# A change to a kernel

A Trainium2 kernel in Tile for eight cores. Each change is traced through the code before it is run; then its result is given, and at the end why.

## The inputs

From the reference program:

~~~python
kernel_name = 'mk_seq_preln_d1_jaxref_r4_f7f46e'
_drawn_inputs = setup_float32
def setup_float32(seed: int=0):
    np.random.seed(seed)
    _w = jnp.asarray
    def _L0_attn_setup():
        import jax, jax.numpy as jnp
        import numpy as np
        B, S, D, N = (16, 512, 256, 16)
        key = jax.random.key(0)
        ks = jax.random.split(key, 8)
        sc = lambda d: 1.0 / np.sqrt(d)
        return {'x': jax.random.normal(ks[0], (B, S, D), jnp.float32), 'WA': jax.random.normal(ks[1], (N, D), jnp.float32) * sc(D), 'WB': jax.random.normal(ks[2], (N, D), jnp.float32) * sc(D), 'WC': jax.random.normal(ks[3], (D, N), jnp.float32) * sc(N), 'WD': jax.random.normal(ks[4], (D, D), jnp.float32) * sc(D), 'bD': jax.random.normal(ks[5], (D,), jnp.float32) * 0.01, 'Wg': jax.random.normal(ks[6], (D, D), jnp.float32) * sc(D), 'bg': jax.random.normal(ks[7], (D,), jnp.float32) * 0.01}
    _L0_attn_in = _L0_attn_setup()
    def _L0_ffn_setup():
        import jax, jax.numpy as jnp
        import numpy as np
        B, S, H = (2, 512, 256)
        E, K, F_EXP, F_SHARED = (16, 2, 128, 256)
        key = jax.random.key(0)
        ks = jax.random.split(key, 9)
        sc = 1.0 / np.sqrt(H)
        scf = 1.0 / np.sqrt(F_EXP)
        scfs = 1.0 / np.sqrt(F_SHARED)
        return {'x': jax.random.normal(ks[0], (B, S, H), dtype=jnp.float32), 'router_w': jax.random.normal(ks[1], (H, E), dtype=jnp.float32) * sc, 'gate_w': jax.random.normal(ks[2], (E, H, F_EXP), dtype=jnp.float32) * sc, 'up_w': jax.random.normal(ks[3], (E, H, F_EXP), dtype=jnp.float32) * sc, 'down_w': jax.random.normal(ks[4], (E, F_EXP, H), dtype=jnp.float32) * scf, 'shared_gate_w': jax.random.normal(ks[5], (H, F_SHARED), dtype=jnp.float32) * sc, 'shared_up_w': jax.random.normal(ks[6], (H, F_SHARED), dtype=jnp.float32) * sc, 'shared_down_w': jax.random.normal(ks[7], (F_SHARED, H), dtype=jnp.float32) * scfs}
    _L0_ffn_in = _L0_ffn_setup()
    _d = {'L0_attn_x': _L0_attn_in['x'], 'L0_attn_WA': _L0_attn_in['WA'], 'L0_attn_WB': _L0_attn_in['WB'], 'L0_attn_WC': _L0_attn_in['WC'], 'L0_attn_WD': _L0_attn_in['WD'], 'L0_attn_bD': _L0_attn_in['bD'], 'L0_attn_Wg': _L0_attn_in['Wg'], 'L0_attn_bg': _L0_attn_in['bg'], 'L0_ffn_router_w': _L0_ffn_in['router_w'], 'L0_ffn_gate_w': _L0_ffn_in['gate_w'], 'L0_ffn_up_w': _L0_ffn_in['up_w'], 'L0_ffn_down_w': _L0_ffn_in['down_w'], 'L0_ffn_shared_gate_w': _L0_ffn_in['shared_gate_w'], 'L0_ffn_shared_up_w': _L0_ffn_in['shared_up_w'], 'L0_ffn_shared_down_w': _L0_ffn_in['shared_down_w']}
    _x0 = _d['L0_attn_x']
    _d['L0_attn_x'] = jax.random.normal(jax.random.fold_in(jax.random.key(0), 1), (16, 512, 256), dtype=_x0.dtype)
    del _x0
    return _d
def setup_float32(seed=0):
    import zlib
    import numpy as np
    out = dict(_drawn_inputs(seed))
    spreads = {}
    factors = {'L0_attn_bD': 7.758, 'L0_attn_bg': 8.0}
    for name, (base, spread) in spreads.items():
        noise = np.random.default_rng([zlib.crc32(name.encode()), seed]).standard_normal(out[name].shape)
        drawn = base * np.exp(spread * noise) if base else spread * noise
        out[name] = jnp.asarray(drawn.astype(out[name].dtype))
    for name, factor in factors.items():
        out[name] = (out[name] * factor).astype(out[name].dtype)
    return out
def setup_inputs():
    return {k: jnp.asarray(v).astype(jnp.bfloat16) for k, v in setup_float32(0).items()}
~~~

## The kernel

This version passes the check below.

~~~python
import concourse.bass as bass
from concourse import mybir
from concourse.libnrt import PhysicalAddress
from concourse.replica_groups import logical_to_physical_core_id, get_dma_mask_from_physical
from concourse.masks import make_identity
BF = mybir.dt.bfloat16
F32 = mybir.dt.float32
I32 = mybir.dt.int32
U32 = mybir.dt.uint32
AF = mybir.ActivationFunctionType
OP = mybir.AluOpType
AX = mybir.AxisListType
ET = mybir.EngineType
E = 16
P = 128
TS = 112
NO = 1024 // (TS + 1)
NT = E + NO
NS = NT * TS
BIG = 8388608.0
CAPS = ((44, 72, 96, TS), (44, 72, TS, TS))
ND = 2
def input_shard_spec():
    return {"L0_attn_x": (("core_a", "core_b", "hbm"), None, None)}
def kernel(tc, ins, outs):
    nc = tc.nc
    out = outs[0]
    with (
        tc.sbuf_pool(name="const", bufs=1) as cp,
        tc.sbuf_pool(name="work", bufs=3) as wp,
        tc.sbuf_pool(name="half", bufs=2) as hp,
        tc.sbuf_pool(name="small", bufs=8) as sp,
        tc.sbuf_pool(name="xg", bufs=5) as xp,
    ):
        rx = cp.tile([P, 8, 2, 4, 256], BF, name="rx")
        osb = [cp.tile([P, 4, 256], BF, name=f"osb{h}") for h in range(2)]
        with tc.collective(replica_groups=[list(range(8))], shared_outs=[rx[:]], sems=6) as cc:
            sems = iter(cc.sems)
            def send(pieces):
                sent = [(next(sems), h, slice(j0, j0 + nj)) for h, j0, nj in pieces]
                for arm in tc.SwitchCoreId([ET.Pool], n=128):
                    rank = arm.logical % 8
                    if rank == 0:
                        if sent[0][0] is cc.sems[0]:
                            cc.wait_entry_barrier(synchronizes=[rx[:]])
                    else:
                        dst = PhysicalAddress.from_phys(
                            logical_to_physical_core_id(arm.logical - rank, arm.node_id_4), node_id=arm.node_id_4)
                        mask = get_dma_mask_from_physical(arm.pa.phys, dst.phys)
                        for sem, h, js in sent:
                            cc.remote_dma(rx[:, rank, h, js, :], osb[h][:, js, :], remote_sem=sem,
                                          pid=dst.pnc, routing_id=dst.rid, dma_engine_mask=mask)
                return sent
            def store(sent):
                ov = out[:, :, :].rearrange("(r h) (p j) d -> h r p j d", h=2, p=P)
                for sem, h, js in sent:
                    nc.scalar.dma_start(out=ov[h, 0][:, js, :], in_=osb[h][:, js, :])
                for arm in tc.SwitchCoreId([ET.Pool, ET.SP], n=128):
                    if arm.logical % 8 == 0:
                        inc = 0
                        for r in range(1, 8):
                            src = logical_to_physical_core_id(arm.logical + r, arm.node_id_4)
                            inc += bin(get_dma_mask_from_physical(src, arm.pa.phys)).count("1")
                        for sem, h, js in sent:
                            cc.wait_inc(sem, inc, acquire=[rx[:, :, h, js, :]])
                            nc.sync.dma_start(out=ov[h, 1:8][:, :, js, :].rearrange("r p j d -> p r j d"), in_=rx[:, 1:8, h, js, :])
            with (
                tc.psum_pool(name="psT", bufs=2) as pst,
                tc.psum_pool(name="psM", bufs=4) as psm,
                tc.psum_pool(name="psV", bufs=2) as psv,
            ):
                K(tc, nc, ins, cp, wp, hp, sp, xp, pst, psm, psv, osb, send, store).run()
class K:
    def __init__(self, tc, nc, ins, cp, wp, hp, sp, xp, pst, psm, psv, osb, send, store):
        self.__dict__.update(locals())
    def t(self, shape, dt=BF):
        return self.pst.tile(shape, dt, name="t")
    def m(self, shape, dt=F32):
        return self.psm.tile(shape, dt, name="m")
    def v(self, shape, dt=F32):
        return self.psv.tile(shape, dt, name="v")
    def run(self):
        self.setup()
        self.ln1(0)
        self.zx(0, (0, 1))
        self.scan(0)
        self.ln1(1)
        self.zx(0, (2, 3))
        self.scan(1)
        self.gate(0)
        self.rank(0)
        self.zx(1, range(4))
        self.gate(1)
        self.pt0 = self.v([P, TS, 4])
        self.fill(self.pt0)
        self.rank(1)
        self.route(1)
        self.dispatch(1, [c for c in range(8) if c % 4 >= ND])
        self.sel = [slice(e, e + 1) for e in range(E)]
        self.experts([(0, t) for t in range(0, E, 4)])
        self.first_blocks()
        self.shared_gu(0)
        self.route(0)
        self.gather(0)
        self.weights(0)
        self.shared_d(0)
        self.weights(1)
        self.experts([(1, t) for t in range(0, E, 4)])
        self.shared_gu(1)
        self.combine(0, (3,))
        self.overflow()
        self.gather(1, (0,))
        s0 = self.send([(0, 0, 2), (0, 2, 2)])
        self.gather(1, (1, 2, 3))
        self.shared_h(1)
        self.shared_d(1)
        for j in range(4):
            self.combine(1, (j,))
        s2 = self.send([(1, j, 1) for j in range(4)])
        self.store(s0 + s2)
    def setup(self):
        nc, cp, ins = self.nc, self.cp, self.ins
        V = nc.vector
        ident = self.ident = cp.tile([P, P], BF, name="ident")
        make_identity(nc, ident[:])
        mhalf = self.mhalf = cp.tile([P, 4], F32, name="mhalf")
        V.memset(mhalf[:], -0.5)
        warm = self.warm = cp.tile([P, 512], BF, name="warm")
        V.memset(warm[:], 0.0)
        pwm = self.m([P, 512])
        for i in range(9):
            nc.tensor.matmul(pwm[:], warm[:, 0:128], warm[:], start=True, stop=True)
        wab = cp.tile([48, 256], BF, name="wab")
        V.memset(wab[:], 0.0)
        wb = self.wb = cp.tile([P, 512], BF, name="wb")
        V.memset(wb[:], 0.0)
        wcT = self.wcT = cp.tile([P, 256], BF, name="wcT")
        V.memset(wcT[:], 0.0)
        self.hsx = []
        for b in range(2):
            h = cp.tile([P, 512], BF, name=f"hsx{b}")
            V.memset(h[:], 0.0)
            V.memset(h[0:1, :], 1.0)
            self.hsx.append(h)
        zt = self.zt = cp.tile([P, 1, 256], BF, name="zt")
        V.memset(zt[:], 0.0)
        dum = cp.tile([1, 1], F32, name="dum")
        nc.scalar.activation(out=dum[:], in_=mhalf[0:1, 0:1], func=AF.Silu)
        ones = self.ones = cp.tile([P, P], BF, name="ones")
        V.memset(ones[:], 1.0)
        tri = self.tri = cp.tile([P, P], BF, name="tri")
        nc.gpsimd.affine_select(out=tri[:], in_=ones[:], pattern=[[1, P]], compare_op=OP.is_gt, fill=0.0,
                                base=0, channel_multiplier=-1)
        ioi = cp.tile([P, 16], I32, name="ioi")
        nc.gpsimd.iota(ioi[:], pattern=[[1, 16]], base=0, channel_multiplier=0)
        iop = cp.tile([P, 1], I32, name="iop")
        nc.gpsimd.iota(iop[:], pattern=[[1, 1]], base=0, channel_multiplier=1)
        self.ioe = cp.tile([P, 16], F32, name="ioe")
        self.late = [V.tensor_copy(out=self.ioe[:], in_=ioi[:])]
        self.iopf = cp.tile([P, 1], F32, name="iopf")
        self.late.append(V.tensor_copy(out=self.iopf[:], in_=iop[:]))
        self.one17 = cp.tile([P, 17], F32, name="one17")
        V.memset(self.one17[:], 1.0)
        self.dse = cp.tile([P, 16], F32, name="dse")
        V.tensor_scalar(out=self.dse[:], in0=self.ioe[:], scalar1=-float(TS), scalar2=float((E - 1) * TS), op0=OP.mult, op1=OP.add)
        self.off = [cp.tile([P, 64], BF, name=f"off{b}") for b in range(2)]
        for b in range(2):
            for j in range(4):
                self.late.append(V.memset(self.off[b][:, 16 * j:16 * j + 16], ((TS - 1) / 2.0 - CAPS[b][j]) / P))
        io4i = cp.tile([P, 4 * TS], I32, name="io4i")
        nc.gpsimd.iota(io4i[:], pattern=[[1, TS], [0, 4]], base=1, channel_multiplier=0)
        self.io4 = cp.tile([P, 1, TS, 4], BF, name="io4")
        self.late.append(V.tensor_copy(out=self.io4[:, 0].rearrange("p s e -> p (s e)"), in_=io4i[:]))
        self.tq = []
        for b in range(2):
            tq = cp.tile([P, 17], F32, name=f"tq{b}")
            V.memset(tq[:, 0:1], 0.0)
            self.tq.append(tq)
        x = ins["L0_attn_x"]
        xt = self.xt = [cp.tile([P, 4, 256], BF, name=f"xt{b}") for b in range(2)]
        wgd = cp.tile([P, 4, 256], BF, name="wgd")
        wc = cp.tile([P, 2, 16], BF, name="wc")
        rw = self.rw = cp.tile([P, 2, 16], BF, name="rw")
        gw = self.gw = cp.tile([P, 2, E, 128], BF, name="gw")
        uw = self.uw = cp.tile([P, 2, E, 128], BF, name="uw")
        dw = self.dw = cp.tile([P, E, 256], BF, name="dw")
        sgw = self.sgw = cp.tile([P, 2, 2, 128], BF, name="sgw")
        suw = self.suw = cp.tile([P, 2, 2, 128], BF, name="suw")
        sdw = self.sdw = cp.tile([P, 2, 256], BF, name="sdw")
        S, A = nc.sync.dma_start, nc.scalar.dma_start
        for q in range(2):
            S(out=xt[0][:, 2 * q:2 * q + 2, :], in_=x[0].rearrange("(p j) d -> p j d", p=P)[:, 2 * q:2 * q + 2, :])
        S(out=xt[1][:], in_=x[1].rearrange("(p j) d -> p j d", p=P))
        A(out=wab[0:16, :], in_=ins["L0_attn_WA"][:, :])
        A(out=wab[32:48, :], in_=ins["L0_attn_WB"][:, :])
        A(out=wgd[:, 0:2, :], in_=ins["L0_attn_Wg"].rearrange("(c p) d -> p c d", p=P))
        S(out=wgd[:, 2:4, :], in_=ins["L0_attn_WD"].rearrange("(c p) d -> p c d", p=P))
        S(out=wc[:], in_=ins["L0_attn_WC"].rearrange("(c p) n -> p c n", p=P))
        S(out=wb[0:1, 0:256], in_=ins["L0_attn_bg"].rearrange("(a d) -> a d", a=1))
        S(out=wb[0:1, 256:512], in_=ins["L0_attn_bD"].rearrange("(a d) -> a d", a=1))
        S(out=rw[:], in_=ins["L0_ffn_router_w"].rearrange("(c p) e -> p c e", p=P))
        self.xs, self.ys = [], []
        for b in range(2):
            xs = nc.dram_tensor(f"xs{b}", [NS, 256], BF)
            self.xs.append(xs)
            self.ys.append(nc.dram_tensor(f"ys{b}", [NS, 256], BF))
        S(out=sgw[:], in_=ins["L0_ffn_shared_gate_w"].rearrange("(c p) (e f) -> p c e f", p=P, f=128))
        S(out=suw[:], in_=ins["L0_ffn_shared_up_w"].rearrange("(c p) (e f) -> p c e f", p=P, f=128))
        S(out=sdw[:], in_=ins["L0_ffn_shared_down_w"].rearrange("(e p) h -> p e h", p=P))
        for b in range(2):
            S(out=self.ys[b][E * TS:NS, :].rearrange("(p a) d -> p a d", p=TS), in_=zt[0:TS].broadcast_to([TS, NO, 256]))
            if b:
                S(out=self.xs[b][:, :].rearrange("(p a) d -> p a d", p=TS), in_=zt[0:TS].broadcast_to([TS, NT, 256]))
        for c in range(2):
            S(out=gw[:, c], in_=ins["L0_ffn_gate_w"].rearrange("e (c p) f -> c p e f", p=P)[c])
            S(out=uw[:, c], in_=ins["L0_ffn_up_w"].rearrange("e (c p) f -> c p e f", p=P)[c])
        S(out=dw[:], in_=ins["L0_ffn_down_w"].rearrange("e p h -> p e h"))
        wabT = self.wabT = cp.tile([P, 2, 48], BF, name="wabT")
        wgdT = self.wgdT = cp.tile([P, 2, 512], BF, name="wgdT")
        pa = self.m([P, 2, 48], BF)
        for k in range(2):
            nc.tensor.transpose(pa[:, k, :], wab[:, k * 128:(k + 1) * 128], ident[0:48, 0:48])
        self.late2 = [V.tensor_copy(out=wabT[:], in_=pa[:])]
        for k in range(2):
            pw = self.m([P, 512], BF)
            for q in range(4):
                nc.tensor.transpose(pw[:, q * 128:(q + 1) * 128], wgd[:, q, k * 128:(k + 1) * 128], ident[:])
            if k == 0:
                nc.scalar.copy(out=wgdT[:, k, :], in_=pw[:])
            else:
                self.late2.append(V.tensor_copy(out=wgdT[:, k, :], in_=pw[:]))
        pc = self.m([16, 256], BF)
        for q in range(2):
            nc.tensor.transpose(pc[:, q * 128:(q + 1) * 128], wc[:, q, :], ident[:])
        nc.scalar.copy(out=wcT[32:48, :], in_=pc[:])
        nc.scalar.mul(out=wb[32:48, 256:512], in_=pc[:], mul=-1.0)
        pr = self.m([P, 16])
        for k in range(2):
            nc.tensor.matmul(pr[:], self.ones[:], rw[:, k, :], start=(k == 0), stop=(k == 1))
        self.rwm = cp.tile([P, 16], BF, name="rwm")
        nc.scalar.mul(out=self.rwm[:], in_=pr[:], mul=-1.0 / 256)
        self.x1 = [cp.tile([P, 4, 256], F32, name=f"x1_{b}") for b in range(2)]
        self.xn2 = [cp.tile([P, 4, 256], BF, name=f"xn2_{b}") for b in range(2)]
        self.x2T = [cp.tile([P, 2, 512], BF, name=f"x2T{b}") for b in range(2)]
        self.idx, self.c12, self.emap, self.inc, self.lg, self.m8, self.xT, self.fin, self.novt = ([None] * 2 for _ in range(9))
        self.sh = [[cp.tile([P, 512], BF, name=f"sh{b}{e}") for e in range(2)] for b in range(2)]
        self.mx = [cp.tile([P, 2, 4], F32, name=f"mx{b}") for b in range(2)]
        self.rs2 = [cp.tile([P, 4, 1], F32, name=f"rs2_{b}") for b in range(2)]
        self.x1T = [cp.tile([P, 2, 512], BF, name=f"x1T{b}") for b in range(2)]
        self.xg, self.st, self.ps = {}, {}, {}
        self.zps, self.last_ab, self.pows = [[], []], None, []
        self.scans, self.tms, self.xns, self.xna, self.x2l, self.ranks = [], [], [], [], [], [None, None]
        self.yg2 = cp.tile([P, 8, 256], BF, name="yg2")
        self.cus = cp.tile([P, 2, 64], F32, name="cus")
        self.slow, self.gus = False, []
        self.yg = [cp.tile([P, 8, 256], BF, name=f"yg{b}") for b in range(2)]
    def stats(self, src, js):
        nc, sp = self.nc, self.sp
        n = len(js)
        st = sp.tile([P, n, 6], F32, name="st")
        mv = sp.tile([P, n, 2], F32, name="mv")
        rs = sp.tile([P, n], F32, name="rs")
        ve = sp.tile([P, n], F32, name="ve")
        for i, j in enumerate(js):
            nc.vector.bn_stats(out=st[:, i, :], in_=src[:, j, :])
            nc.vector.bn_aggr(out=mv[:, i, :], in_=st[:, i, :])
        self.ve = nc.vector.tensor_scalar(out=ve[:], in0=mv[:, :, 1], scalar1=1e-5, scalar2=None, op0=OP.add)
        i = nc.gpsimd.tensor_tensor(out=rs[:], in0=ve[:], in1=self.mhalf[:, 0:n], op=OP.pow)
        self.pows.append(i)
        return mv, rs
    def after(self, inst, prev, reason):
        self.tc.add_manual_dep(inst.ins, prev.ins.name,
                               mybir.DependencyInfo(mybir.DependencyClass.NoSync, mybir.DependencyReason.DATA), reason=reason)
    def ln1(self, b):
        nc, wp, hp = self.nc, self.wp, self.hp
        V = nc.vector
        xt = self.xt[b]
        xn = hp.tile([P, 4, 256], BF, name="xn")
        xT = self.xT[b] = hp.tile([P, 2, 128, 4], BF, name="xT")
        for js in ((0, 1), (2, 3)):
            mv, rs = self.stats(xt, js)
            nc.gpsimd.tensor_scalar(out=self.mx[b][:, 0, js[0]:js[0] + 2], in0=mv[:, :, 0], scalar1=1.0, scalar2=None, op0=OP.mult)
            nc.gpsimd.tensor_scalar(out=self.mx[b][:, 1, js[0]:js[0] + 2], in0=mv[:, :, 0], scalar1=-1.0, scalar2=None, op0=OP.mult)
            for i, j in enumerate(js):
                n = V.tensor_scalar(out=xn[:, j, :], in0=xt[:, j, :], scalar1=mv[:, i, 0:1], scalar2=rs[:, i:i + 1],
                                op0=OP.subtract, op1=OP.mult)
                if b == 1 and js[0]:
                    self.after(n, self.scans[0], "the first half goes first")
                if b == 0 and j == 1:
                    for o in self.late2:
                        self.after(o, n, "the rows go first")
                if b == 0 and j == 3:
                    for o in self.late:
                        self.after(o, n, "the rows go first")
                pt = self.t([P, 2, 128])
                for k in range(2):
                    nc.tensor.transpose(pt[:, k, :], xn[:, j, k * 128:(k + 1) * 128], self.ident[:])
                nc.scalar.copy(out=xT[:, :, :, j], in_=pt[:])
    def zx(self, b, js):
        nc, xT = self.nc, self.xT[b]
        for j in js:
            zp = self.m([P, 512])
            self.zps[b].append(zp)
            i = nc.tensor.matmul(zp[:], xT[:, 0, :, j], self.wgdT[:, 0, :], start=True, stop=False)
            if self.last_ab is not None:
                self.after(i, self.last_ab, "the scan waits for those")
            nc.tensor.matmul(zp[:], xT[:, 1, :, j], self.wgdT[:, 1, :], start=False, stop=False)
    def scan(self, b):
        nc, wp = self.nc, self.wp
        V = nc.vector
        hsx, xT = self.hsx[b], self.xT[b]
        pab = self.t([48, 512], F32)
        xTf = xT[:].rearrange("p k t j -> p k (t j)")
        for k in range(2):
            last = nc.tensor.matmul(pab[:], self.wabT[:, k, :], xTf[:, k, :], start=(k == 0), stop=(k == 1))
        a_sb = wp.tile([48, 512], F32, name="a_sb")
        nc.scalar.activation(out=a_sb[32:48, :], in_=pab[0:16, :], func=AF.Tanh)
        i = V.tensor_tensor_scan(out=hsx[32:48, :], data0=a_sb[32:48, :], data1=pab[32:48, :], initial=0.0,
                             op0=OP.mult, op1=OP.add)
        self.last_ab = last
        self.scans.append(i)
    def gate(self, b):
        nc, wp, sp = self.nc, self.wp, self.sp
        V = nc.vector
        xt, hsx, xT = self.xt[b], self.hsx[b], self.xT[b]
        hv = hsx[:].rearrange("p (t j) -> p t j", j=4)
        zps = self.zps[b]
        x1, xn2 = self.x1[b], self.xn2[b]
        x1v = self.x1T[b][:].rearrange("p k (j t) -> p k j t", j=4)
        for js in ((0, 1), (2, 3)):
            for j in js:
                vp = self.v([P, 256])
                zp = zps[j]
                nc.tensor.matmul(vp[:], self.ident[:], xt[:, j, :], start=True, stop=False)
                nc.tensor.matmul(zp[:], hv[:, :, j], self.wb[:], start=False, stop=True)
                nc.tensor.matmul(vp[:], hv[:, :, j], self.wcT[:], start=False, stop=True)
                th = wp.tile([P, 256], F32, name="th")
                nc.scalar.activation(out=th[:], in_=zp[:, 0:256], func=AF.Tanh, scale=0.5)
                tm = wp.tile([P, 256], F32, name="tm")
                i = V.scalar_tensor_tensor(out=tm[:], in0=th[:], scalar=1.0, in1=zp[:, 256:512], op0=OP.subtract, op1=OP.mult)
                self.tms.append(i)
                if b == 1:
                    self.after(i, self.xns[0], "the first half goes first")
                V.scalar_tensor_tensor(out=x1[:, j, :], in0=tm[:], scalar=-0.5, in1=vp[:], op0=OP.mult, op1=OP.add)
                xb = wp.tile([P, 256], BF, name="xb")
                if j % 2:
                    last = V.tensor_scalar(out=xb[:], in0=x1[:, j, :], scalar1=self.mx[b][:, 0, j:j + 1], scalar2=None, op0=OP.subtract)
                else:
                    nc.scalar.activation(out=xb[:], in_=x1[:, j, :], func=AF.Identity, bias=self.mx[b][:, 1, j:j + 1])
                pt = self.t([P, 2, 128])
                for k in range(2):
                    nc.tensor.transpose(pt[:, k, :], xb[:, k * 128:(k + 1) * 128], self.ident[:])
                x2l = nc.scalar.copy(out=x1v[:, :, j, :], in_=pt[:])
            mv, rs = self.stats(x1, js)
            if b == 0 and js[0] == 0:
                self.after(self.scans[1], self.ve, "the first half goes first")
            nm = sp.tile([P, 1], F32, name="nm")
            V.scalar_tensor_tensor(out=nm[:], in0=mv[:, 0, 0:1], scalar=-1.0, in1=rs[:, 0:1], op0=OP.mult, op1=OP.mult)
            nc.gpsimd.tensor_scalar(out=self.rs2[b][:, js[0]:js[0] + 2, 0], in0=rs[:], scalar1=1.0, scalar2=None, op0=OP.mult)
            for i, j in enumerate(js):
                if i == 0:
                    xna = nc.scalar.activation(out=xn2[:, j, :], in_=x1[:, j, :], func=AF.Identity, scale=rs[:, 0:1], bias=nm[:])
                    self.after(xna, x2l, "the router goes first")
                else:
                    nc.gpsimd.tensor_scalar(out=xn2[:, j, :], in0=x1[:, j, :], scalar1=mv[:, i, 0:1], scalar2=rs[:, i:i + 1],
                                            op0=OP.subtract, op1=OP.mult)
        self.xns.append(last)
        self.xna.append(xna)
        self.x2l.append(x2l)
    def x2t(self, b):
        nc = self.nc
        x2v = self.x2T[b][:].rearrange("p k (j t) -> p k j t", j=4)
        for j in range(4):
            pt = self.t([P, 2, 128])
            for k in range(2):
                nc.tensor.transpose(pt[:, k, :], self.xn2[b][:, j, k * 128:(k + 1) * 128], self.ident[:])
            nc.scalar.copy(out=x2v[:, :, j, :], in_=pt[:])
    def rank(self, b):
        nc, wp, hp = self.nc, self.wp, self.hp
        V = nc.vector
        x1v = self.x1T[b][:].rearrange("p k (j t) -> p k j t", j=4)
        lp = self.t([P, 4, 16], F32)
        for j in range(4):
            for k in range(2):
                nc.tensor.matmul(lp[:, j, :], x1v[:, k, j, :], self.rw[:, k, :], start=(k == 0), stop=False, skip_group_check=True)
                self.logit = nc.tensor.matmul(lp[:, j, :], x1v[:, k, j, :], self.rwm[:], start=False, stop=(k == 1), skip_group_check=True)
        lg = self.lg[b] = hp.tile([P, 4, 17], F32, name="lg")
        m8 = self.m8[b] = hp.tile([P, 4, 8], F32, name="m8")
        i8 = hp.tile([P, 4, 8], U32, name="i8")
        for j in range(4):
            V.max(out=m8[:, j, :], in_=lp[:, j, :])
            V.max_index(out=i8[:, j, :], in_max=m8[:, j, :], in_values=lp[:, j, :])
        i = nc.scalar.copy(out=lg[:, :, 0:16], in_=lp[:])
        if b == 1:
            self.after(self.xna[1], i, "the router goes first")
        ef = hp.tile([P, 8, 1], F32, name="ef")
        V.tensor_copy(out=ef[:, :, 0].rearrange("p (k j) -> p k j", k=2), in_=i8[:, :, 0:2].rearrange("p j k -> p k j"))
        mk = hp.tile([P, 8, 16], BF, name="mk")
        self.mki = V.tensor_tensor(out=mk[:], in0=ef[:].broadcast_to([P, 8, 16]),
                        in1=self.ioe[:].rearrange("p (o e) -> p o e", o=1).broadcast_to([P, 8, 16]), op=OP.is_equal)
        cr = self.t([P, 64], F32)
        for k in range(2):
            mkf = mk[:, 4 * k:4 * k + 4, :].rearrange("p j e -> p (j e)")
            nc.tensor.matmul(cr[:], self.tri[:], mkf, start=(k == 0), stop=False, skip_group_check=True)
            for s in range(1, 4):
                i = nc.tensor.matmul(cr[:, 16 * s:64], self.ones[:], mkf[:, 0:64 - 16 * s], start=False, stop=(k == 1 and s == 3),
                                 skip_group_check=True)
        cu = self.t([P, 64], F32)
        nc.tensor.matmul(cu[:], self.ones[:], self.off[b][:], start=True, stop=False, skip_group_check=True)
        for k in range(2):
            mkf = mk[:, 4 * k:4 * k + 4, :].rearrange("p j e -> p (j e)")
            for s in range(4):
                nc.tensor.matmul(cu[:, 16 * s:64], self.ones[:], mkf[:, 0:64 - 16 * s], start=False, stop=(k == 1 and s == 3),
                                 skip_group_check=True)
        self.ranks[b] = cu, cr, ef, mk
        if b == 0:
            sel = wp.tile([P, 64], BF, name="sel")
            mkv = mk[:].rearrange("p (k j) e -> p k (j e)", k=2)
            V.tensor_tensor(out=sel[:], in0=mkv[:, 0], in1=mkv[:, 1], op=OP.add)
            self.sl = hp.tile([P, 4, 1, 16], BF, name="sl")
            V.scalar_tensor_tensor(out=self.sl[:, :, 0, :], in0=cr[:].rearrange("p (j e) -> p j e", j=4), scalar=1.0,
                                   in1=sel[:].rearrange("p (j e) -> p j e", j=4), op0=OP.add, op1=OP.mult)
            crs = hp.tile([P, 64], F32, name="crs")
            nc.scalar.copy(out=self.cus[:, b, :], in_=cu[:])
            nc.scalar.copy(out=crs[:], in_=cr[:])
            self.ranks[b] = None, crs, ef, mk
    def route(self, b):
        nc, wp, hp = self.nc, self.wp, self.hp
        V = nc.vector
        cu, cr, ef, mk = self.ranks[b]
        crv = cr[:].rearrange("p (o j e) -> p o j e", o=1, j=4)
        mkv = mk[:].rearrange("p (k j) e -> p k j e", k=2)
        mp = wp.tile([P, 2, 4, 16], F32, name="mp")
        i = V.tensor_tensor(out=mp[:], in0=mkv, in1=crv.broadcast_to([P, 2, 4, 16]), op=OP.mult)
        if b == 0:
            self.after(i, self.lasto, "not urgent")
        pf = wp.tile([P, 8], F32, name="pf")
        V.tensor_reduce(out=pf[:], in_=mp[:].rearrange("p k j e -> p (k j) e"), axis=AX.X, op=OP.add)
        ix = self.idx[b] = hp.tile([P, 8], U32, name="ix")
        ps = self.ps[b] = hp.tile([P, 8], F32, name="ps") if b else ix
        V.scalar_tensor_tensor(out=ps[:], in0=ef[:, :, 0], scalar=float(TS), in1=pf[:], op0=OP.mult, op1=OP.add)
        if b == 1:
            ov = wp.tile([P, 8], F32, name="ov")
            V.tensor_scalar(out=ov[:], in0=pf[:], scalar1=float(TS), scalar2=4096.0, op0=OP.is_ge, op1=OP.mult)
            self.fin[1] = V.tensor_tensor(out=ix[:], in0=ps[:], in1=ov[:], op=OP.add)
            crs = hp.tile([P, 64], F32, name="crs")
            nc.scalar.copy(out=self.cus[:, b, :], in_=cu[:])
            nc.scalar.copy(out=crs[:], in_=cr[:])
            self.ranks[b] = None, crs, ef, mk
    def first_blocks(self):
        nc, wp, hp = self.nc, self.wp, self.hp
        V = nc.vector
        _, crs, _, mk = self.ranks[1]
        mkv = mk[:].rearrange("p (k j) e -> p k j e", k=2)
        sel, sl = wp.tile([P, 16 * ND], BF, name="sel1"), hp.tile([P, ND, 4, 1, 4], BF, name="sl1")
        i = V.tensor_tensor(out=sel[:], in0=mkv[:, 0, 0:ND].rearrange("p j e -> p (j e)"),
                            in1=mkv[:, 1, 0:ND].rearrange("p j e -> p (j e)"), op=OP.add)
        self.after(i, self.lasto, "the first half goes first")
        V.scalar_tensor_tensor(out=sl[:].rearrange("p j g o e -> p (j g o e)"), in0=crs[:, 0:16 * ND], scalar=1.0,
                               in1=sel[:], op0=OP.add, op1=OP.mult)
        self.oh1 = []
        for j in range(ND):
            n = CAPS[1][j]
            oh = self.cp.tile([P, 4, n, 4], BF, name=f"oh1{j}")
            V.tensor_tensor(out=oh[:], in0=sl[:, j].broadcast_to([P, 4, n, 4]),
                            in1=self.io4[:, :, 0:n, :].broadcast_to([P, 4, n, 4]), op=OP.is_equal)
            self.oh1.append(oh)
    def slots(self, b):
        nc, wp, hp = self.nc, self.wp, self.hp
        V = nc.vector
        _, cr, ef, mk = self.ranks[b]
        tq = self.tq[b]
        V.tensor_scalar(out=tq[:, 1:17], in0=self.cus[:, b, 48:64], scalar1=1.0 / TS, scalar2=BIG, op0=OP.mult, op1=OP.add)
        V.tensor_scalar(out=tq[:, 1:17], in0=tq[:, 1:17], scalar1=-BIG, scalar2=0.0, op0=OP.add, op1=OP.max)
        inc = hp.tile([P, 17], F32, name="inc")
        V.tensor_tensor_scan(out=inc[:], data0=self.one17[:], data1=tq[:], initial=0.0, op0=OP.mult, op1=OP.add)
        dl = wp.tile([P, 1, 16], F32, name="dl")
        V.scalar_tensor_tensor(out=dl[:, 0, :], in0=inc[:, 0:16], scalar=float(TS), in1=self.dse[:], op0=OP.mult, op1=OP.add)
        pm = wp.tile([P, 1, 4, 16], F32, name="pm")
        V.scalar_tensor_tensor(out=pm[:, 0], in0=cr[:].rearrange("p (j e) -> p j e", j=4), scalar=float(TS),
                               in1=dl[:].broadcast_to([P, 4, 16]), op0=OP.is_ge, op1=OP.mult)
        mp = wp.tile([P, 2, 4, 16], F32, name="mp")
        V.tensor_tensor(out=mp[:], in0=mk[:].rearrange("p (k j) e -> p k j e", k=2), in1=pm[:].broadcast_to([P, 2, 4, 16]), op=OP.mult)
        pf = wp.tile([P, 8], F32, name="pf")
        V.tensor_reduce(out=pf[:], in_=mp[:].rearrange("p k j e -> p (k j) e"), axis=AX.X, op=OP.add)
        V.tensor_tensor(out=self.idx[b][:], in0=self.ps[b][:], in1=pf[:], op=OP.add)
        self.inc[b] = inc
    def dispatch(self, b, cs):
        nc, idx = self.nc, self.idx[b]
        for c in cs:
            j = c % 4
            i = nc.gpsimd.indirect_dma_start(out=self.xs[b][:, :], out_offset=bass.IndirectOffsetOnAxis(ap=idx[:, c:c + 1], axis=0),
                                             in_=self.xn2[b][:, j, :], in_offset=None, bounds_check=NS - 1, oob_is_err=False)
            self.tc.declare_no_dep(i.ins, group=f"dispatch{b}{len(cs)}", reason="each token's slots are its own")
            self.tc.add_to_no_dep_group(f"dispatch{b}{len(cs)}", i.ins)
    def weights(self, b):
        nc, wp, hp = self.nc, self.wp, self.hp
        V = nc.vector
        inc, lg, m8 = self.inc[b], self.lg[b], self.m8[b]
        i = V.tensor_copy(out=lg[:, :, 16:17], in_=m8[:, :, 1:2])
        self.after(i, self.lasto, "not urgent")
        t0 = wp.tile([P, 4, 17], F32, name="t0")
        V.tensor_tensor(out=t0[:], in0=m8[:, :, 0:1].broadcast_to([P, 4, 17]), in1=lg[:], op=OP.subtract)
        V.tensor_tensor(out=t0[:], in0=t0[:], in1=self.rs2[b][:].broadcast_to([P, 4, 17]), op=OP.mult)
        nc.scalar.activation(out=t0[:], in_=t0[:], func=AF.Tanh, scale=0.5)
        V.tensor_scalar(out=t0[:], in0=t0[:], scalar1=1.0, scalar2=None, op0=OP.add)
        V.reciprocal(out=t0[:], in_=t0[:])
        V.tensor_scalar(out=t0[:], in0=t0[:], scalar1=2.0, scalar2=-1.0, op0=OP.mult, op1=OP.add)
        c12 = self.c12[b] = hp.tile([P, 2, 4], F32, name="c12")
        sm = wp.tile([P, 4], F32, name="sm")
        V.tensor_reduce(out=sm[:], in_=t0[:, :, 0:16], axis=AX.X, op=OP.add)
        V.reciprocal(out=c12[:, 0, :], in_=sm[:])
        V.tensor_tensor(out=c12[:, 1, :], in0=t0[:, :, 16], in1=c12[:, 0, :], op=OP.mult)
    def emaps(self):
        nc, wp, hp = self.nc, self.wp, self.hp
        V = nc.vector
        for b in range(2):
            le = wp.tile([1, 16, E - 1], F32, name="le")
            V.tensor_tensor(out=le[:], in0=self.inc[b][0:1, 1:E].rearrange("p (o e) -> p o e", o=1).broadcast_to([1, 16, E - 1]),
                            in1=self.ioe[0:1, :].rearrange("p (t o) -> p t o", o=1).broadcast_to([1, 16, E - 1]), op=OP.is_le)
            el = wp.tile([1, 16], F32, name="el")
            V.tensor_reduce(out=el[:], in_=le[:], axis=AX.X, op=OP.add)
            em = self.emap[b] = hp.tile([1, 16], I32, name="em")
            V.tensor_copy(out=em[:], in_=el[:])
    def shared_gu(self, b):
        nc, wp = self.nc, self.wp
        x2T = self.x2T[b]
        for e in range(2):
            gp, up = self.m([P, 512]), self.m([P, 512])
            for k in range(2):
                nc.tensor.matmul(gp[:], self.sgw[:, k, e, :], x2T[:, k, :], start=(k == 0), stop=(k == 1))
            for k in range(2):
                nc.tensor.matmul(up[:], self.suw[:, k, e, :], x2T[:, k, :], start=(k == 0), stop=(k == 1))
            sg = wp.tile([P, 512], BF, name="sgs")
            nc.scalar.activation(out=sg[:], in_=gp[:], func=AF.Silu)
            if b == 0:
                nc.vector.tensor_tensor(out=self.sh[b][e][:], in0=sg[:], in1=up[:], op=OP.mult)
            else:
                us = wp.tile([P, 512], BF, name="us")
                nc.scalar.copy(out=us[:], in_=up[:])
                self.gus.append((sg, us))
    def shared_h(self, b):
        for e, (sg, us) in enumerate(self.gus):
            self.nc.vector.tensor_tensor(out=self.sh[b][e][:], in0=sg[:], in1=us[:], op=OP.mult)
    def shared_d(self, b):
        nc = self.nc
        for q in range(2):
            ys = self.v([P, 2, 256])
            for e in range(2):
                for i in range(2):
                    j = 2 * q + i
                    nc.tensor.matmul(ys[:, i, :], self.sh[b][e][:, j * 128:(j + 1) * 128], self.sdw[:, e, :],
                                     start=(e == 0 and i == 0), stop=(e == 1 and i == 1), skip_group_check=True)
            x1v = self.x1[b][:, 2 * q:2 * q + 2, :]
            nc.vector.tensor_tensor(out=x1v, in0=ys[:], in1=x1v, op=OP.add)
    def overflow(self):
        nc, wp = self.nc, self.wp
        mc, nv = wp.tile([1, 1], F32, name="mc"), wp.tile([1, 1], I32, name="nv")
        i = nc.vector.tensor_reduce(out=mc[:], in_=self.cus[0:1].rearrange("p b e -> p (b e)"), axis=AX.X, op=OP.max)
        self.after(i, self.lasto, "not urgent")
        nc.vector.tensor_scalar(out=nv[:], in0=mc[:], scalar1=(TS + 1) / 2.0, scalar2=None, op0=OP.add)
        most = nc.values_load(nv[0:1, 0:1], engines=[ET.PE, ET.Activation, ET.DVE, ET.SP, ET.Pool], min_val=0, max_val=1024,
                              skip_runtime_bounds_check_because="a count of a half's 512 tokens, and less than 128")
        with self.tc.If(most > TS):
            self.slow = True
            nc.sync.dma_start(out=self.xs[0][:, :].rearrange("(p a) d -> p a d", p=TS), in_=self.zt[0:TS].broadcast_to([TS, NT, 256]))
            for b in range(2):
                self.slots(b)
            self.emaps()
            for b in range(2):
                _, es = nc.values_load_multi_w_load_instructions(
                    self.emap[b][0:1, 0:NO], engines=[ET.PE], min_val=0, max_val=E - 1,
                    skip_runtime_bounds_check_because="a count of 15 experts at most")
                self.sel = [slice(e, e + 1) for e in range(E)] + [bass.ds(r, 1) for r in es]
                self.dispatch(b, range(8))
                for t in range(0, NT, 4):
                    self.load(b, (t,))
                    self.experts([(b, t)])
            self.yg[0] = self.yg2
            self.gather(0)
            self.combine(0, range(4))
    def load(self, b, tiles):
        xv = self.xs[b][:, :].rearrange("(t p) d -> p t d", p=TS)
        for t0 in tiles:
            n = min(4, NT - t0)
            xg = self.xp.tile([P, 4, 256], BF, name="xg")
            i = self.nc.sync.dma_start(out=xg[0:TS, 0:n, :], in_=xv[:, t0:t0 + n, :])
            if not self.slow:
                self.after(i, self.lasts, "the slots' rows come late")
                self.lasts = i
            self.xg[b, t0] = xg
    def experts(self, groups):
        n = len(groups)
        for i in range(n + 2):
            if i < n:
                self.ex_t(*groups[i])
            if 1 <= i <= n:
                self.ex_gu(*groups[i - 1])
            if i >= 2:
                self.ex_d(*groups[i - 2])
                if self.slow:
                    continue
                b, t = groups[i - 2]
                if (b, t) == (0, 0):
                    self.x2t(0)
                if (b, t) == (1, 4):
                    self.x2t(1)
                if b == 1 and t in (0, 4, 8):
                    self.combine(0, (t // 4,), self.lasty)
                for b, t in {(0, 0): ((1, 0), (1, 4)), (0, 4): ((1, 8), (1, 12))}.get(groups[i - 2], ()):
                    self.load(b, (t,))
    def ex_t(self, b, t0):
        nc, wp = self.nc, self.wp
        n = min(4, NT - t0)
        if b == 0 and not self.slow:
            return self.ex_o(t0)
        if not self.slow:
            return self.ex_m(t0)
        xg = self.xg[b, t0]
        pt = self.t([P, 2, 4, 128])
        for q in range(n):
            for k in range(2):
                nc.tensor.transpose(pt[:, k, q, 0:TS], xg[0:TS, q, k * 128:(k + 1) * 128], self.ident[0:TS, 0:TS])
        xsT = self.xsT = wp.tile([P, 2, 4, 128], BF, name="xsT")
        nc.scalar.copy(out=xsT[:, 0, 0:n, 0:TS], in_=pt[:, 0, 0:n, 0:TS])
        nc.vector.tensor_copy(out=xsT[:, 1, 0:n, 0:TS], in_=pt[:, 1, 0:n, 0:TS])
        self.st[b, t0] = xsT
    def fill(self, pt):
        return self.nc.tensor.matmul(pt[:].rearrange("p s e -> p (s e)"), self.warm[:, 0:128], self.warm[:, 0:4 * TS],
                                     start=True, stop=True, skip_group_check=True)
    def ex_o(self, e0):
        nc, wp = self.nc, self.wp
        oh = wp.tile([P, 4, TS, 4], BF, name="oh")
        first = nc.vector.tensor_tensor(out=oh[:], in0=self.sl[:, :, :, e0:e0 + 4].broadcast_to([P, 4, TS, 4]),
                                in1=self.io4[:].broadcast_to([P, 4, TS, 4]), op=OP.is_equal)
        self.lasto = first
        self.after(first, self.fin[1] if e0 > 4 else self.mki if e0 else self.xns[1], "the second half is waited for")
        xsT = wp.tile([P, 2, 4, 128], BF, name="xsT")
        for k in range(2):
            pt = self.v([P, TS, 4]) if e0 or k else self.pt0
            if pt is self.pt0:
                self.after(self.fill(pt), self.logit, "the second half is waited for")
            for j in (3, 0, 1, 2):
                m = CAPS[0][j]
                i = nc.tensor.matmul(pt[:, 0:m].rearrange("p s e -> p (s e)"), self.xn2[0][:, j, k * 128:(k + 1) * 128],
                                     oh[:, j, 0:m].rearrange("p s e -> p (s e)"), start=(j == 3), stop=(j == 2), skip_group_check=True)
                if e0 == 0 and j == 3:
                    self.after(i, self.logit, "the second half is waited for")
            nc.scalar.copy(out=xsT[:, k, :, 0:TS], in_=pt[:].rearrange("p s e -> p e s"))
        self.st[0, e0] = xsT
    def ex_m(self, e0):
        nc, xg = self.nc, self.xg[1, e0]
        xsT = self.wp.tile([P, 2, 4, 128], BF, name="xsT")
        for k in range(2):
            ks = slice(k * 128, (k + 1) * 128)
            pt = self.t([P, TS, 4], F32)
            for j in range(ND):
                nc.tensor.matmul(pt[:, 0:CAPS[1][j]].rearrange("p s e -> p (s e)"), self.xn2[1][:, j, ks],
                                 self.oh1[j][:, e0 // 4].rearrange("p s e -> p (s e)"), start=(j == 0), stop=False, skip_group_check=True)
            for q in range(4):
                nc.tensor.matmul(pt[:, :, q], xg[0:TS, q, ks], self.ident[0:TS, 0:TS], start=False, stop=(q == 3), skip_group_check=True)
            nc.scalar.copy(out=xsT[:, k, :, 0:TS], in_=pt[:].rearrange("p s e -> p e s"))
        self.st[1, e0] = xsT
    def ex_gu(self, b, t0):
        nc, wp, sel = self.nc, self.wp, self.sel
        n = min(4, NT - t0)
        xsT = self.st[b, t0]
        gp, up = self.m([P, 4, 128]), self.m([P, 4, 128])
        for w, o in ((self.gw, gp), (self.uw, up)):
            for q in range(n):
                for k in range(2):
                    nc.tensor.matmul(o[:, q, 0:TS], w[:, k, sel[t0 + q], :], xsT[:, k, q, 0:TS], start=(k == 0), stop=(k == 1))
        sg = wp.tile([P, 4, 128], BF, name="sg")
        nc.scalar.activation(out=sg[:, 0:n, 0:TS], in_=gp[:, 0:n, 0:TS], func=AF.Silu)
        h = wp.tile([P, 4, 128], BF, name="h")
        nc.vector.tensor_tensor(out=h[:, 0:n, 0:TS], in0=sg[:, 0:n, 0:TS], in1=up[:, 0:n, 0:TS], op=OP.mult)
        self.st[b, t0] = h
    def ex_d(self, b, t0):
        nc, wp, sel = self.nc, self.wp, self.sel
        n = min(4, NT - t0)
        h = self.st[b, t0]
        yv = self.ys[b][:, :].rearrange("(t p) d -> p t d", p=TS)
        yo = self.xp.tile([P, 4, 256], BF, name="yo")
        for q in range(0, n, 2):
            m = min(2, n - q)
            yp = (self.v if b or self.slow else self.t)([P, 2, 256], F32)
            for i in range(m):
                nc.tensor.matmul(yp[0:TS, i, :], h[:, q + i, 0:TS], self.dw[:, sel[t0 + q + i], :], start=True, stop=True)
            if q:
                self.lasty = nc.vector.tensor_copy(out=yo[0:TS, q:q + m, :], in_=yp[0:TS, 0:m])
            else:
                nc.scalar.copy(out=yo[0:TS, q:q + m, :], in_=yp[0:TS, 0:m])
        i = nc.sync.dma_start(out=yv[:, t0:t0 + n, :], in_=yo[0:TS, 0:n, :])
        if not self.slow:
            if (b, t0) != (0, 0):
                self.after(i, self.lasts, "the slots' rows come late")
            self.lasts = i
    def gather(self, b, js=range(4)):
        nc = self.nc
        for j in js:
            for k in range(2):
                c = 4 * k + j
                nc.gpsimd.indirect_dma_start(out=self.yg[b][:, c, :], out_offset=None, in_=self.ys[b][:, :],
                                             in_offset=bass.IndirectOffsetOnAxis(ap=self.idx[b][:, c:c + 1], axis=0))
    def combine(self, b, js, prev=None):
        nc, wp = self.nc, self.wp
        for j in js:
            ac = wp.tile([P, 256], F32, name="ac")
            i = nc.vector.scalar_tensor_tensor(out=ac[:], in0=self.yg[b][:, j, :], scalar=self.c12[b][:, 0, j:j + 1],
                                           in1=self.x1[b][:, j, :], op0=OP.mult, op1=OP.add)
            if prev is not None:
                self.after(i, prev, "not urgent")
            if j:
                self.after(i, self.lastc, "in this order")
            self.lastc = nc.vector.scalar_tensor_tensor(out=self.osb[b][:, j, :], in0=self.yg[b][:, 4 + j, :],
                                           scalar=self.c12[b][:, 1, j:j + 1], in1=ac[:], op0=OP.mult, op1=OP.add)
~~~

## The check

Each version is built for the chip and then run in the instruction-level simulator with its race detector on. The run must end, and the outputs must be finite and agree with the reference within bounds. A version can fail by a data race, a semaphore race, a deadlock, NaN or inf, wrong values, a read of memory that it has not written, or a refusal by the build. The simulator fills memory that was never written with NaN and refuses most reads of bytes that still belong to an earlier tile. Tile gives a tile its slot at its first write; tiles of one tag take their slots in the order in which the code first writes them, while other ready work may be reordered; a deadlock over slots is found when the kernel is built.

## Change 1, to the kernel above

~~~diff
--- before.py
+++ after.py
@@ -99,8 +99,9 @@
         self.sel = [slice(e, e + 1) for e in range(E)]
         self.experts([(0, t) for t in range(0, E, 4)])
         self.first_blocks()
+        self.route(0)
+        self.overflow()
         self.shared_gu(0)
-        self.route(0)
         self.gather(0)
         self.weights(0)
         self.shared_d(0)
@@ -108,10 +109,8 @@
         self.experts([(1, t) for t in range(0, E, 4)])
         self.shared_gu(1)
         self.combine(0, (3,))
-        self.overflow()
-        self.gather(1, (0,))
         s0 = self.send([(0, 0, 2), (0, 2, 2)])
-        self.gather(1, (1, 2, 3))
+        self.gather(1)
         self.shared_h(1)
         self.shared_d(1)
         for j in range(4):
@@ -203,12 +202,11 @@
         for b in range(2):
             xs = nc.dram_tensor(f"xs{b}", [NS, 256], BF)
             self.xs.append(xs)
-            self.ys.append(nc.dram_tensor(f"ys{b}", [NS, 256], BF))
+            self.ys.append(nc.dram_tensor(f"ys{b}", [E * TS + NS, 256], BF))
         S(out=sgw[:], in_=ins["L0_ffn_shared_gate_w"].rearrange("(c p) (e f) -> p c e f", p=P, f=128))
         S(out=suw[:], in_=ins["L0_ffn_shared_up_w"].rearrange("(c p) (e f) -> p c e f", p=P, f=128))
         S(out=sdw[:], in_=ins["L0_ffn_shared_down_w"].rearrange("(e p) h -> p e h", p=P))
         for b in range(2):
-            S(out=self.ys[b][E * TS:NS, :].rearrange("(p a) d -> p a d", p=TS), in_=zt[0:TS].broadcast_to([TS, NO, 256]))
             if b:
                 S(out=self.xs[b][:, :].rearrange("(p a) d -> p a d", p=TS), in_=zt[0:TS].broadcast_to([TS, NT, 256]))
         for c in range(2):
@@ -250,7 +248,6 @@
         self.xg, self.st, self.ps = {}, {}, {}
         self.zps, self.last_ab, self.pows = [[], []], None, []
         self.scans, self.tms, self.xns, self.xna, self.x2l, self.ranks = [], [], [], [], [], [None, None]
-        self.yg2 = cp.tile([P, 8, 256], BF, name="yg2")
         self.cus = cp.tile([P, 2, 64], F32, name="cus")
         self.slow, self.gus = False, []
         self.yg = [cp.tile([P, 8, 256], BF, name=f"yg{b}") for b in range(2)]
@@ -573,12 +570,11 @@
                     skip_runtime_bounds_check_because="a count of 15 experts at most")
                 self.sel = [slice(e, e + 1) for e in range(E)] + [bass.ds(r, 1) for r in es]
                 self.dispatch(b, range(8))
+                nc.vector.tensor_scalar(out=self.idx[b][:], in0=self.idx[b][:], scalar1=float(E * TS), scalar2=None, op0=OP.add)
                 for t in range(0, NT, 4):
                     self.load(b, (t,))
                     self.experts([(b, t)])
-            self.yg[0] = self.yg2
-            self.gather(0)
-            self.combine(0, range(4))
+        self.sel, self.slow = [slice(e, e + 1) for e in range(E)], False
     def load(self, b, tiles):
         xv = self.xs[b][:, :].rearrange("(t p) d -> p t d", p=TS)
         for t0 in tiles:
@@ -665,7 +661,8 @@
         nc, wp, sel = self.nc, self.wp, self.sel
         n = min(4, NT - t0)
         xsT = self.st[b, t0]
-        gp, up = self.m([P, 4, 128]), self.m([P, 4, 128])
+        ps = self.v if self.slow else self.m
+        gp, up = ps([P, 4, 128]), ps([P, 4, 128])
         for w, o in ((self.gw, gp), (self.uw, up)):
             for q in range(n):
                 for k in range(2):
@@ -679,15 +676,16 @@
         nc, wp, sel = self.nc, self.wp, self.sel
         n = min(4, NT - t0)
         h = self.st[b, t0]
-        yv = self.ys[b][:, :].rearrange("(t p) d -> p t d", p=TS)
+        yv = self.ys[b][E * TS if self.slow else 0:, :].rearrange("(t p) d -> p t d", p=TS)
         yo = self.xp.tile([P, 4, 256], BF, name="yo")
         for q in range(0, n, 2):
             m = min(2, n - q)
-            yp = (self.v if b or self.slow else self.t)([P, 2, 256], F32)
+            yp = (self.v if b and not self.slow else self.t)([P, 2, 256], F32)
             for i in range(m):
                 nc.tensor.matmul(yp[0:TS, i, :], h[:, q + i, 0:TS], self.dw[:, sel[t0 + q + i], :], start=True, stop=True)
             if q:
-                self.lasty = nc.vector.tensor_copy(out=yo[0:TS, q:q + m, :], in_=yp[0:TS, 0:m])
+                c = nc.scalar.copy if b and t0 == E - 4 else nc.vector.tensor_copy
+                self.lasty = c(out=yo[0:TS, q:q + m, :], in_=yp[0:TS, 0:m])
             else:
                 nc.scalar.copy(out=yo[0:TS, q:q + m, :], in_=yp[0:TS, 0:m])
         i = nc.sync.dma_start(out=yv[:, t0:t0 + n, :], in_=yo[0:TS, 0:n, :])
~~~

### Trace

1. The diff, hunk by hunk.
   - `run`: `route(0)` and `overflow()` now sit between `first_blocks()` and `shared_gu(0)`. The late `overflow()` goes, and `gather(1)` becomes one call after `send`.
   - `setup`: `ys{b}` grows to `E * TS + NS` rows, the zero fill of `ys` rows `E*TS:NS` goes, and so does `yg2`.
   - `overflow`: `idx[b]` gets `E*TS` added after the dispatch. The second `gather(0)`/`combine(0)` goes, and `sel` and `slow` are reset after the If.
   - `ex_gu`: `gp`, `up` come from tag `v` when slow.
   - `ex_d`: the `yv` base row is 1792 when slow, `yp` comes from `t` when slow, and one copy for (1, 12) moves to ScalarE.

2. Constants. TS = 112, NO = 1024 // 113 = 9, NT = 25, NS = 2800, E*TS = 1792. The new `ys` has 4592 rows = 41 * 112, so `"(t p) d -> p t d"` with p = 112 divides on the fast view. The slow view has 2800 rows = 25 * 112. The slice `E * TS if self.slow else 0:` parses as a start with an open end. Shapes close.

3. Can a gather read unwritten `ys` rows, now that the fill is gone? In the untaken case every cumulative count is within its cap, so pf <= 111 and idx = 112*e + pf <= 1791. Fast `ex_d` writes rows 0..1791 in four groups of 4 tiles. In the taken case idx lies in 1792..4591, which the slow groups t = 0, 4, ..., 24 write (n = 4 six times, then n = 1). `ov` adds 4096 only where pf >= TS, which is the taken case, and there `slots` rewrites `idx` from `ps`. Closed.

4. When is the If taken? `off` contributes 55.5 - CAPS through the 128-row ones matmul, and `cu` adds the cumulative counts. `nv` adds 56.5, so `most` = max(count - cap) + 112. The branch is taken only if some count exceeds its cap. Mean counts per expert are 16, 32, 48, 64 against caps of 44, 72, 96 or 112, and 112. The untaken case is the ordinary one.

5. Are the inputs of `overflow` ready at its new place? `cus[:, 0]` is written in `rank(0)` and `cus[:, 1]` in `route(1)`, both earlier. `ps[0]` and `idx[0]` come from `route(0)`, which was moved in front of it. `ranks[0]` and `ranks[1]` both hold `crs, ef, mk`. `self.lasto` was set in `ex_o`. Closed by the new order of the calls.

6. PSUM tags in the slow body. One group takes `pt` (tag `t`), `gp` and `up` (tag `v`, 2 slots), then `yp` once or twice (tag `t`, 2 slots). Each is at most 2 KiB, one bank. `pt` is finished before `yp` needs its slot back, and `gp`/`up` end with `h`. `pt0` and `cu` ended earlier, in `ex_o(0)` and `route(1)`. No cycle shows.

7. Host-side state that outlives the If. Python traces the If body whether or not the chip will take it. `slow` and `sel` are reset. What of `self.xg`, `self.st`, `self.lasty`, `self.lasts`?
   - `lasty` is set again by `ex_d(1, t)` just before `combine(0, (t // 4,), self.lasty)`.
   - `lasts` is guarded by `if not self.slow`.
   - `st[1, t]` is rewritten by `ex_m` before `ex_gu` reads it.
   - `xg` needs its own step.

8. `self.xg` by hand. During `experts([(0, t) ...])`, `load` creates fast tiles: after (0, 0) for `xg[1,0]` and `xg[1,4]`, after (0, 4) for `xg[1,8]` and `xg[1,12]`. Their reader is `ex_m`, run from `experts([(1, t) ...])`, which stands after the new `overflow()`. Inside the If, for b = 1, the loop runs `self.load(b, (t,))` for t = 0, 4, 8, 12, 16, 20, 24. `load` ends with `self.xg[b, t0] = xg`, outside the `if not self.slow` guard. First trip: `xg[1, 0]` now names the slow tile. t = 12: `xg[1, 12]` likewise. Nothing restores the four keys.

9. Afterwards `ex_m(0)` executes `xg = self.xg[1, e0]` and feeds `xg[0:TS, q, ks]` to the matmuls with `self.ident[0:TS, 0:TS]`. That tile's only writer is the `dma_start` inside the If. With the branch untaken the tile has no writer in the run. The fast tiles that did receive the slots' rows have no reader left.

10. What do those bytes hold? Tag `xg` has 5 slots. The fast tiles filled up to four of them and, having no readers, can be released after their loads. The slow tiles then take slots from the free ones. A slow b = 1 tile therefore lies either on a slot that a fast load filled under another tile's ownership, or on one never filled in this run. The first is a refused read of an earlier tile's bytes, the second is memory that was never written, which the simulator fills with NaN. The exact slot for each tile is the scheduler's choice, but neither case gives the tile its own data.

11. Could slot demand deadlock the build before that? Slow b = 0 uses one tile at a time. For b = 1 the tiles of t = 0, 4, 8, 12 stay live past the If, leaving one slot, which t = 16, 20, 24 use in turn, each released after its transposes. Five slots are enough, with the fast tiles released early.

12. The remaining places. `tensor_scalar` on uint32 `idx` computes in fp32, and values up to 4591 are exact. `nc.scalar.copy` reads PSUM and writes bf16 SBUF; the Trainium skill's PSUM page lets ScalarE read PSUM. The store of `osb[0]` no longer has a second combine to wait for, and the send follows all four `combine(0, ...)`. `gather(1)` follows the (1, t) stores through `ys[1]`. These close.

13. Weighing. The one fault is the overwritten `self.xg[1, 0..12]`, and it holds on every schedule in which a core skips the overflow branch. It is met at the first `ex_m` matmul that reads `xg`, before any output could show NaN or a wrong value. The forecast is a refused read of memory that its own tile never had written.

Verdict before the run: it reads memory that it has not written, or goes out of bounds (chance of passing: 4 in 100).

### Result

The version read memory that it had not written, or went out of bounds.

~~~text
concourse.bass_interp.WorkerFailure: Worker process crashed during simulation: 1 (exit code 1), 2 (exit code 1), 3 (exit code 1), 4 (exit code 1), 5 (exit code 1), 6 (exit code 1), 7 (exit code 1), 8 (exit code 1)
Worker 1 raised RuntimeError: Attempt to read data for sbuf tensor xg_1381 (id: 235) accessed memory that's potentially conflicting with
- xg_834 (line 582, id: 163)
(The other workers' errors are in this exception's `raised`, and on stderr.)
~~~

## Trying a fix

Steps 8 to 10 found this fault. `xg_1381` is likely a tile of the branch, read by `ex_m` through the overwritten `self.xg[1, t0]`, and `xg_834`, from line 582, likely the slot's earlier tile. The four fast tiles must be named again after the If.

~~~diff
--- before.py
+++ after.py
@@ -559,4 +559,5 @@
         most = nc.values_load(nv[0:1, 0:1], engines=[ET.PE, ET.Activation, ET.DVE, ET.SP, ET.Pool], min_val=0, max_val=1024,
                               skip_runtime_bounds_check_because="a count of a half's 512 tokens, and less than 128")
+        fast = dict(self.xg)
         with self.tc.If(most > TS):
             self.slow = True
@@ -575,5 +576,5 @@
                     self.load(b, (t,))
                     self.experts([(b, t)])
-        self.sel, self.slow = [slice(e, e + 1) for e in range(E)], False
+        self.sel, self.slow, self.xg = [slice(e, e + 1) for e in range(E)], False, fast
     def load(self, b, tiles):
         xv = self.xs[b][:, :].rearrange("(t p) d -> p t d", p=TS)
~~~

`ex_m` again reads the tiles that the loads before the If filled. These four now stay live across the branch, so its tiles share the fifth `xg` slot in turn, each released after its transposes and none read after the If. The remaining risks are a slot order that the build refuses, and a hidden fault in the gathers over `ys`, whose upper rows are written only in the branch. The indices stay below 1792 when it is skipped, so a pass is likely. Chance of passing: 83 in 100.

The patched version deadlocked.

~~~text
concourse.bass_interp.DeadlockException: Deadlock detected!
Tile xg_1038 (needed by I-954, BassTileConditionalBlock from kernel.py::562) is waiting for a slot of tag 'xg' (without tag= or offset=, a tile's tag is its name) of pool 'xg' (bufs=5); only 4 of that tag's slots are held (by xg_832, xg_834, xg_883, xg_885), but this control-flow block can't start until as many are free as its body uses.
If the tiles on a line above must be live at the same time, raise bufs= for their tag or give some of them another tag.
Core 0, ins I-1700, InstDMACopy from kernel.py::702 deadlocked waiting for instruction I-1037, InstTensorScalarPtr from kernel.py::574 to complete in instruction I-1700
Core 0, ins I-1700, InstDMACopy from kernel.py::702 deadlocked waiting for instruction I-1336, InstDMACopy from kernel.py::692 to complete in instruction I-1700
[cut]
~~~

### A second try, on top of the first

The first fault is gone, but the first patch fell short on slots. Its readers in `ex_m` keep the four fast tiles, `xg_832`, `xg_834`, `xg_883` and `xg_885`, live past the If. The block at line 562 starts only when as many `xg` slots are free as its body uses. The body makes 14 such tiles, seven per half, so it likely asks for all five, and one is left. The gather at line 702 then waits for the `idx` addition at 574 and a store at 692, both inside the block; the rest is cut. The branch's tiles need a tag with no tile live across it. `yo` has five slots of the same shape, and its tiles end with their stores. Using it takes no more SBUF, where raising `bufs` would.

~~~diff
--- before.py
+++ after.py
@@ -581,5 +581,5 @@
         for t0 in tiles:
             n = min(4, NT - t0)
-            xg = self.xp.tile([P, 4, 256], BF, name="xg")
+            xg = self.xp.tile([P, 4, 256], BF, name="yo" if self.slow else "xg")
             i = self.nc.sync.dma_start(out=xg[0:TS, 0:n, :], in_=xv[:, t0:t0 + n, :])
             if not self.slow:
~~~

The block now asks for no `xg` slot, and all `yo` slots come free once the four stores of the first half end. Inside, each group first writes its loaded tile and then its output tile, so at least two of five slots are enough and no cycle arises. The four fast tiles stay valid until `ex_m`. The risk is another tag held across the block, named in the cut part, or a fault that appears only after it runs. Chance of passing: 85 in 100.

The patched version passed the check.

The pass confirms that `ex_m` reads the four fast tiles, and that the block can start once its tiles use tag `yo`. The two patches together cure the fault; the second was not tested alone, and the patched version was not run on a chip. Inside the branch, loads and outputs now share five slots. The first try's "its tiles share the fifth `xg` slot in turn" is false: the block never started with one slot free.

## Why change 1 failed

The rule that decides the first fault is the check's: the simulator refuses most reads of bytes that still belong to an earlier tile. Before the change, `overflow()` stood after `experts([(1, t) ...])`, so nothing after the branch read the four keys that it had rebound.

The second rule is in the deadlock message: a control-flow block whose tiles of a tag hold no slots yet, as those of tag `xg` here, cannot start until as many of that tag's slots are free as its body uses. Tiles of that tag held for a reader after the block can therefore stop it, even where its own tiles could take turns on one slot. Before the change the four tiles had been read by then. In the failing version they had lost their readers.

By the code a chip would be harmed: the matmuls would take whatever lies in a slot that the skipped load never filled (not run).

The trace in hindsight. Steps 8 to 10 decided it: the overwritten keys, the reader after the branch, and the refused read of an earlier tile's bytes. The result settles which of step 10's two cases came first. Step 11's "with the fast tiles released early" carries its count: it fits the failing version, where those tiles had no reader. A pass does not show that the branch was taken.

To carry over. When a block traced under a runtime If moves ahead of later code, list every Python attribute and dictionary key that its helpers rebind, and check that each later reader still names a tile written when the branch is skipped. Then check, tag by tag, that the tiles kept for those readers leave free the slots that the block needs to start.
